# A change to a kernel

A Trainium2 kernel in raw Bass. Each change is traced through the code before it is run; then its result is given, and at the end why.

## The inputs

The reference program's inputs, by name, type and shape:

~~~text
L0_attn_x: float32 [8, 512, 128]
L0_attn_ln1_g: float32 [128]
L0_attn_ln1_b: float32 [128]
L0_attn_Wq: float32 [128, 1024]
L0_attn_Wk: float32 [128, 1024]
L0_attn_Wv: float32 [128, 1024]
L0_attn_Wo: float32 [1024, 128]
L0_attn_ln2_g: float32 [128]
L0_attn_ln2_b: float32 [128]
L0_attn_Wf1: float32 [128, 512]
L0_attn_Wf2: float32 [512, 128]
L0_ffn_gate_w: float32 [128, 8]
L0_ffn_gate_b: float32 [8]
L0_ffn_w1: float32 [8, 128, 512]
L0_ffn_b1: float32 [8, 512]
L0_ffn_w2: float32 [8, 512, 128]
L0_ffn_b2: float32 [8, 128]
~~~

## The kernel

This version passes the check below. Parts that the changes do not touch are left out, as marked.

~~~python
from contextlib import ExitStack
import concourse.bass as bass
from concourse import mybir
F32 = mybir.dt.float32
F32R = mybir.dt.float32r
BF16 = mybir.dt.bfloat16
U32 = mybir.dt.uint32
I32 = mybir.dt.int32
ALU = mybir.AluOpType
ACT = mybir.ActivationFunctionType
AX = mybir.AxisListType
P = 128
B, T, D = 8, 512, 128
CH = T // P
H, DH = 16, 64
PAIRS = H // 2
DV1 = DH + 1
NF = 4
F = NF * P
E = 8
TOKENS = B * T
EPS_LN = 1e-5
EPS_DEN = 1e-6
WIDE = 2 * P
REGION = TOKENS + WIDE
PAIR_ROWS = 2 * TOKENS
ROW = 132
TILES = 39
RING = 8
YRING = 6
EARLY = 17
DUMMY = TILES - PAIR_ROWS // WIDE
PAD_DEST = PAIR_ROWS
DUMMY_DEST = PAD_DEST + E * WIDE
WORK = 19
RESULTS = DUMMY_DEST + E * WIDE
TWO_ROWS = 2 * T * (B - 2)
SETTLED = TWO_ROWS // WIDE + E - 1
UNITS = [(b, 0, CH) for b in range(B - 2)] + [(b, c, CH // 2) for b in (B - 2, B - 1) for c in (0, CH // 2)]
TURN = list(range(10))
BY_PE = list(range(2, 10))
READ = 8
def build(nc, x_d, ln1_g, ln1_b, wq_d, wk_d, wv_d, wo_d, ln2_g, ln2_b, wf1_d, wf2_d,
          gate_w, gate_b, w1_d, b1_d, w2_d, b2_d, out_d):
    rows_d = nc.dram_tensor("routed_rows", (E * REGION + DUMMY * WIDE, ROW), F32, kind="Internal").ap()
    res_d = nc.dram_tensor("expert_results", (RESULTS, D), F32, kind="Internal").ap()
    x3_d = nc.dram_tensor("moe_input", (TOKENS, D), F32, kind="Internal").ap()
    with ExitStack() as ctx:
        def sb(name, shape, dt=F32):
            return ctx.enter_context(nc.sbuf_tensor(name, shape, dt))
        def sem(name):
            return ctx.enter_context(nc.semaphore(name))
        wq = [sb(f"wq_{k}", [P, H * DH], F32R) for k in ("hi", "lo")]
        wk = [sb(f"wk_{k}", [P, H * DH], F32R) for k in ("hi", "lo")]
        wv = [sb(f"wv_{k}", [P, H * DH], F32R) for k in ("hi", "lo")]
        wo = [sb(f"wo_{k}", [P, PAIRS * D], F32R) for k in ("hi", "lo")]
        wf1 = [sb(f"wf1_{k}", [P, F], F32R) for k in ("hi", "lo")]
        wf2 = [sb(f"wf2_{k}", [P, F], F32R) for k in ("hi", "lo")]
# ... lines 59 to 66 left out
        before = sb("before", [P, P], BF16)
# ... lines 68 to 76 left out
        PARTS = [(0, 0, P), (1, 0, P), (2, 0, 512), (0, P, 1024), (1, P, 1024), (2, 512, 1024)]
# ... lines 78 to 85 left out
        def take(n, back=None):
            if back is not None:
                spot[0] = back
            a = spot[0]
            spot[0] += n
            return work[:, a:a + n]
        def chunks(ap):
            return ap.rearrange("p (c d) -> p c d", c=CH)
# ... lines 94 to 119 left out
        MS = TOKENS // WIDE
        gt32 = take(E * MS).rearrange("p (e m) -> p e m", e=E)
        REST = TILES - EARLY
        le = take(EARLY * E, ring_end).rearrange("p (t e) -> p t e", e=E)
        assert SETTLED + RING == TILES and spot[0] <= 11 * T
        le2 = take(REST * 2 * E, 12 * T).rearrange("p (t e) -> p t e", e=2 * E)
        assert spot[0] <= 13 * T
# ... lines 127 to 184 left out
        def ps(name, n):
            return ctx.enter_context(nc.psum_tensor(name, [P, n * 512], F32))
# ... lines 187 to 199 left out
        q_mm, k_mm, v_mm, sc_mm, kt_mm, u_mm, o_mm, ot_mm, wo_mm = (
            sem(n) for n in ("q_mm", "k_mm", "v_mm", "sc_mm", "kt_mm", "u_mm", "o_mm", "ot_mm", "wo_mm"))
        q_relu, q_exp, k_relu, k_exp, v_sb, kt_sb, ot_hi, yT_sb = (
            sem(n) for n in ("q_relu", "q_exp", "k_relu", "k_exp", "v_sb", "kt_sb", "ot_hi", "yT_sb"))
        q_phi, k_phi, a_msk, s_part, s_sb, o_den, o_sb, ot_lo = (
            sem(n) for n in ("q_phi", "k_phi", "a_msk", "s_part", "s_sb", "o_den", "o_sb", "ot_lo"))
        ln_st, ln_mv, ln_ve, ln_r, ln_x = ([sem(f"{a}{n}") for n in range(3)]
                                           for a in ("ln_st", "ln_mv", "ln_ve", "ln_r", "ln_x"))
# ... lines 208 to 225 left out
        def x_of(b):
            return x_d[bass.ds(b, 1), :, :].rearrange("o (c p) d -> p (o c) d", p=P)
        CST_ALL = 14
        PLAN_ROWS = 13
        PLAN_EARLY = PLAN_ROWS + 4
        PLAN_CLASSES = PLAN_EARLY + 5
        PLAN_PADS = PLAN_CLASSES + 2
        PLAN_DONE = PLAN_PADS + 16
        HALF = NF // 2
        TP_STEPS = 4
        RK_STEPS = 5
        def applied(u):
            return sum(UNITS[v][2] for v in TURN[:TURN.index(u) + 1])
        def unit_rows(u):
            ub, c, n = UNITS[u]
            return xc[:, ub, c:c + n, :]
        def unit_pairs(u, k):
            ub, c, n = UNITS[u]
            return z[ub][:, c:c + n, k, :]
        def unit_bank(u):
            bk = (bkB, bkY, bkF, bkC, bkE, bkA, bkH, bkG)[BY_PE.index(u)]
            n = UNITS[u][2]
            return bk[:, 0:n * P].rearrange("p (c d) -> p c d", c=n)
        def apart(eng):
            eng.wait_ge(nh_set, 1)
        block = ctx.enter_context(nc.Block())
        @block.sync
        def _(sp):
# ... lines 254 to 259 left out
            def load_xln(b):
                sp.wait_ge(f1_mm, b)
                sp.dma_start(xln, x_of(b)).then_inc(ld_xln, 16)
            def sequence(b):
                if b > 0:
                    sp.wait_ge(xx_sb, b)
                    sp.dma_start(xres, x_of(b)).then_inc(ld_xres, 16)
                if b + 2 < B:
                    load_xln(b + 2)
                if b + 2 < E:
                    sp.wait_ge(w1lo, b + 1)
                    sp.dma_start(stage[:, b % 2, :], w1_d[b + 2]).then_inc(ld_stage[b % 2], 16)
                if b > 0:
                    store_x3(b - 1)
            def store_x3(b):
                sp.wait_ge(ln_x[2], b + 1)
                sp.dma_start(x3_d[bass.ds(b * T, T), :].rearrange("(c p) d -> p c d", p=P),
                             routed[:, :, 0, 0:D]).then_inc(x3_st, 16)
# ... lines 278 to 289 left out
            def load_tile(t):
                n = t % RING
                at = sp.value_load(tile_r[0:1, t:t + 1], min_val=0, max_val=E * REGION + (DUMMY - 1) * WIDE)
                if t >= RING:
                    sp.wait_ge(res_st[n], 32 * (t // RING))
                sp.dma_start(xg[n], rows_d[bass.ds(at, WIDE), :].rearrange("(p k) w -> p k w", k=2)
                             ).then_inc(ld_xg[n], 16)
# ... lines 297 to 299 left out
            sp.wait_ge(sct, 16 * 2 * CH * (B - 2))
            sp.wait_ge(k_phi, PAIRS * B)
            for t in range(EARLY - 1):
                load_tile(t)
# ... lines 304 to 317 left out
            def load_unit(u):
                b, c, n = UNITS[u]
                at = 2 * (b * T + c * P)
                sp.dma_start(z[b][:, c:c + n, :, :], res_d[at:at + 2 * n * P, :].rearrange(
                    "(c p k) d -> p c k d", p=P, k=2)).then_inc(ld_z[u], 16)
            def store_unit(u):
                b, c, n = UNITS[u]
                sp.wait_ge(c_out, applied(u))
                sp.dma_start(out_d[b, c * P:(c + n) * P, :].rearrange("(c p) d -> p c d", p=P),
                             unit_rows(u)).then_inc(out_st, 16)
# ... lines 328 to 337 left out
        def _(pe):
            def split3(out, w, wcols, m, mcols, first=True, last=True):
                pe.matmul(out, w[0][:, wcols], m[0][:, mcols], start=first, stop=False)
                pe.matmul(out, w[1][:, wcols], m[0][:, mcols], start=False, stop=False)
                return pe.matmul(out, w[0][:, wcols], m[1][:, mcols], start=False, stop=last)
            def blk(c, n=P):
                return slice(c * n, (c + 1) * n)
            ALLT = slice(0, T)
            def turn(out, src):
                for c in range(CH):
                    mm = pe.transpose(out[:, blk(c)], src(c), ident[:, :])
                return mm
            def q_proj(par, p):
                split3(bkA[:, :], wq, blk(p), hT[par], ALLT).then_inc(q_mm, 1)
            def k_proj(par, p):
                split3(bkB[:, :], wk, blk(p), hT[par], ALLT).then_inc(k_mm, 1)
            def v_proj(par, half, c, bk=bkE):
                h, out = hT[par], bk[:, :]
                pe.matmul(out, h[0][:, blk(c)], wv[0][:, blk(half, 512)], start=True, stop=False)
                pe.matmul(out, h[1][:, blk(c)], wv[0][:, blk(half, 512)], start=False, stop=False)
                pe.matmul(out, h[0][:, blk(c)], wv[1][:, blk(half, 512)], start=False, stop=True).then_inc(v_mm, 1)
            def front_t(b):
                pe.wait_ge(ln_x[0], b + 1)
                turn(bkB, lambda c: xln[:, c, :]).then_inc(f1_mm, 1)
            def otr(g):
                pe.wait_ge(o_sb, g + 1)
                turn(bkF, lambda c: on[:, c, :]).then_inc(ot_mm, 1)
            def wo_acc(g):
                p = g % PAIRS
                pe.wait_ge(ot_lo, g + 1)
                if p == 0 and g > 0:
                    pe.wait_ge(yT_sb, g // PAIRS)
                split3(bkY[:, :], wo, blk(p), oT, ALLT, first=(p == 0), last=(p == PAIRS - 1)).then_inc(wo_mm, 1)
            def y_t(b, out):
                pe.wait_ge(yT_sb, b + 1)
                turn(out, lambda c: colT[:, blk(c)]).then_inc(yt_mm, 1)
            def h2_t(b, out):
                pe.wait_ge(ln_x[1], b + 1)
                turn(out, lambda c: x1[:, c, :]).then_inc(h2_mm, 1)
            def ffn1(b, f, out):
                if f == 0:
                    pe.wait_ge(h2_lo, b + 1)
                split3(out[:, :], wf1, blk(f), h2T, ALLT).then_inc(ff1_mm, 1)
            def ffn2(b, out):
                for f in range(NF):
                    pe.wait_ge(g_lo, b * NF + f + 1)
                    g = [gT[0][:, f, :], gT[1][:, f, :]]
                    mm = split3(out[:, :], wf2, blk(f), g, ALLT, first=(f == 0), last=(f == NF - 1))
                mm.then_inc(ff2_mm, 1)
            def y2_t(b, out):
                pe.wait_ge(y2_sb, b + 1)
                turn(out, lambda c: colT[:, blk(c)]).then_inc(y2_mm, 1)
            def x3_t(b, out):
                pe.wait_ge(ln_x[2], b + 1)
                turn(out, lambda c: routed[:, c, 0, 0:D]).then_inc(x3_mm, 1)
            def gate(b, out):
                pe.wait_ge(x3T_sb, b + 1)
                for c in range(CH):
                    mm = pe.matmul(out[:, blk(c, E)], colT[:, blk(c)], gw[:, :], start=True, stop=True)
                mm.then_inc(gate_mm, 1)
            def ranks(b, out):
                pe.wait_ge(tp, (b + 1) * TP_STEPS)
                flat = chosen[:, :, :].rearrange("p c e -> p (c e)")
                pe.matmul(out[:, 0:CH * E], before[:, :], flat, start=True, stop=False)
                for c in range(1, CH):
                    pe.matmul(out[:, c * E:CH * E], ones_b[:, :], flat[:, 0:(CH - c) * E], start=False,
                              stop=(c == CH - 1))
                for c in range(CH):
                    mm = pe.matmul(out[:, CH * E:(CH + 1) * E], ones_b[:, :], chosen[:, c, :], start=(c == 0),
                                   stop=(c == CH - 1))
                mm.then_inc(rank_mm, 1)
            HEADS = [slice(h * DH, (h + 1) * DH) for h in range(2)]
            def columns(g):
                b, p = g // PAIRS, g % PAIRS
                pe.wait_ge(kt_sb, g + 1)
                pe.wait_ge(v_sb, 2 * CH * b + (CH if p < PAIRS // 2 else 2 * CH))
                for c in range(CH - 1):
                    for h, hs in enumerate(HEADS):
                        mm = pe.matmul(bkC[hs, blk(c, DV1)], ktok[:, c, hs],
                                       va[:, c, 2 * p + h, :], start=True, stop=True)
                mm.then_inc(u_mm, 1)
                pe.wait_ge(a_msk, g + 1)
                for c in range(CH):
                    for h in range(2):
                        for rows in HEADS:
                            pe.matmul((bkG, bkH)[h][rows, blk(c, DV1)], am[h][:, c, rows],
                                      va[:, c, 2 * p + h, :], start=(c == 0), stop=False)
            def across(g):
                cur = g % 2
                pe.wait_ge(s_sb, g + 1)
                for c in range(1, CH):
                    if c == 2 and g + 1 < B * PAIRS:
                        pe.wait_ge(v_sb, min(CH + g + 1, 2 * CH * B))
                    for n, rows in enumerate(HEADS):
                        for h, hs in enumerate(HEADS):
                            mm = pe.matmul((bkG, bkH)[h][rows, blk(c, DV1)], qT[cur][hs, blk(2 * c + n, DH)],
                                           state[hs, c - 1, :], start=False, stop=(c == CH - 1))
                mm.then_inc(o_mm, 1)
            def scores(g):
                cur = g % 2
                for c in range(CH):
                    for n, rows in enumerate(HEADS):
                        for h, hs in enumerate(HEADS):
                            mm = pe.matmul((bkE, bkF)[h][rows, blk(c)], kT[cur][hs, blk(2 * c + n, DH)],
                                           qT[cur][hs, blk(c)], start=True, stop=True)
                mm.then_inc(sc_mm, 1)
            def keys_t(g):
                for c in range(CH - 1):
                    mm = pe.transpose(bkC[:, blk(c)], kT[g % 2][:, blk(c)], ident[:, :])
                mm.then_inc(kt_mm, 1)
            def a_free(g):
                pe.wait_ge(q_phi, min(g + 2, B * PAIRS))
            def b_free(g):
                pe.wait_ge(k_phi, min(g + 2, B * PAIRS))
            def step(b, p):
                g = b * PAIRS + p
                first, last = b == 0, b == B - 1
                nxt = g + 1 < B * PAIRS
                npar, np_ = (g + 1) // PAIRS % 2, (g + 1) % PAIRS
                if g > 0:
                    columns(g - 1)
                    if p == 2 and not first:
                        a_free(g - 1)
                        y_t(b - 1, bkA)
                    if p == 3 and not last:
                        b_free(g - 1)
                        front_t(b + 1)
                    across(g - 1)
                if g == 0:
                    pe.wait_ge(k_phi, 1)
                if g > 1:
                    pe.wait_ge(ot_lo, g - 1)
                if p == 4 and not first:
                    pe.wait_ge(gelu_sb, b * NF)
                scores(g)
                if p != 3:
                    keys_t(g)
                if not first:
                    if p == 3:
                        h2_t(b - 1, bkC)
                    if p == 5:
                        y2_t(b - 1, bkB)
                    if p == 6:
                        x3_t(b - 1, bkB)
                if p == 1 and g > 1:
                    wo_acc(g - 2)
                if nxt:
                    a_read = {2: [(x1_sb, b)], 5: [(y2_sb, b)], 7: [(lg_sb, b)]}.get(p, [])
                    if p == 0 and b > 1:
                        a_read = [(cnt_sb, b)]
                    for what, count in a_read:
                        if not first:
                            pe.wait_ge(what, count)
                    if g == 0:
                        pe.wait_ge(wlo, 5)
                    q_proj(npar, np_)
                if p in (5, 6):
                    wo_acc(g - 2)
                if nxt:
                    if p == 3 and not last:
                        pe.wait_ge(h32_sb, b + 2)
                    b_read = {5: [(s3_sb, b)], 6: [(x3T_sb, b)]}.get(p, [])
                    for what, count in b_read:
                        if not first:
                            pe.wait_ge(what, count)
                    k_proj(npar, np_)
                if g == 2:
                    pe.wait_ge(wof_lo, 1)
                if g > 1 and p not in (1, 5, 6):
                    wo_acc(g - 2)
                if p == 3:
                    if not first:
                        pe.wait_ge(h232_sb, b)
                    keys_t(g)
                pe.wait_ge(a_msk, g + 1)
                if g == 0:
                    pe.wait_ge(wlo, 6)
                if p < CH:
                    v_proj(b % 2, 1, p)
                elif not last:
                    pe.wait_ge(h_lo, b + 2)
                    v_proj(1 - b % 2, 0, p - CH)
                if g > 0:
                    otr(g - 1)
                if not first:
                    if p == 3:
                        a_free(g)
                        ffn1(b - 1, 0, bkA)
                        b_free(g)
                        ffn1(b - 1, 1, bkB)
                        pe.wait_ge(v_sb, CH + g + 1)
                        ffn1(b - 1, 2, bkE)
                        pe.wait_ge(ot_lo, g)
                        ffn1(b - 1, 3, bkF)
                    if p == 4:
                        a_free(g)
                        ffn2(b - 1, bkA)
                    if p == 6:
                        a_free(g)
                        gate(b - 1, bkA)
                    if p == 7 and not last:
                        a_free(g)
                        ranks(b - 1, bkA)
            pe.wait_ge(cst, 2)
            front_t(0)
            pe.wait_ge(cst, CST_ALL)
            pe.wait_ge(h_lo, 1)
            pe.wait_ge(wlo, 1)
            q_proj(0, 0)
            pe.wait_ge(wlo, 2)
            k_proj(0, 0)
            pe.wait_ge(wlo, 3)
            for c in range(CH):
                v_proj(0, 0, c, (bkC, bkE, bkF, bkG)[c])
            pe.wait_ge(v_sb, CH)
            for b in range(B):
                for p in range(PAIRS):
                    step(b, p)
            X, L, Y, R, S = bank[0], bank[2:4], bank[5:7], bank[1], bank[7]
            def expert(t):
                return pe.value_load(tile_e[0:1, t:t + 1], min_val=0, max_val=E - 1)
            def rows_t(t):
                n = t % RING
                if t >= 1:
                    pe.wait_ge(xt_lo, t)
                pe.wait_ge(ld_xg[n], 16 * (t // RING + 1))
                for k in range(2):
                    mm = pe.transpose(X[:, blk(k)], xg[n][:, k, 0:D], ident[:, :])
                mm.then_inc(xt_mm, 1)
            def layer1(t):
                pe.wait_ge(w1_now_hi, t + 1)
                pe.wait_ge(w1_now_lo, t + 1)
                pe.wait_ge(xt_lo, t + 1)
                a = xT[t % 2]
                for f in range(NF):
                    if t >= 1 and f % HALF == 0:
                        pe.wait_ge((ht_a, ht_v)[f // HALF], t)
                    out = L[f // 2][:, blk(f % 2, WIDE)]
                    split3(out, w1_now[t % 2], blk(f), a, slice(0, WIDE)).then_inc(l1_mm, 1)
# ... lines 577 to 590 left out
            def unit_sum(u):
                pe.wait_ge(ld_z[u], 16)
                out = unit_bank(u)
                pe.matmul(out, ident[:, :], unit_pairs(u, 0), start=True, stop=False)
                pe.matmul(out, ident[:, :], unit_pairs(u, 1), start=False, stop=False)
                pe.matmul(out, ident[:, :], unit_rows(u), start=False, stop=True).then_inc(c_mm, 1)
            b = B - 1
            def ffn1_three():
                for f, bk in enumerate((bkF, R, S)):
                    ffn1(b, f, bk)
            def ffn1_last():
                pe.wait_ge(gelu_sb, b * NF + 1)
                ffn1(b, NF - 1, bkF)
            def x3_tail():
                pe.wait_ge(y2_sb, B)
                x3_t(b, R)
            def gate_tail():
                pe.wait_ge(s3_sb, B)
                gate(b, S)
            pe.wait_ge(plan, PLAN_ROWS)
            g_last = B * PAIRS - 1
            columns(g_last)
            e = {0: expert(0)}
            ranks(B - 2, bkB)
            wo_acc(g_last - 1)
            across(g_last)
            rows_t(0)
            otr(g_last)
# ... lines 619 to 674 left out
        def _(act):
            def copy(out, src):
                return act.activation(out, src, ACT.Copy)
            def y_copy(b):
                act.wait_ge(wo_mm, PAIRS * (b + 1))
                copy(colT, bkY[:, :]).then_inc(yT_sb, 1)
            def front_scale(b, reuse):
                act.wait_ge(f1_mm, b + 1)
                if reuse:
                    act.wait_ge(h_lo, b)
                act.activation(h32, bkB[:, :], ACT.Identity, bias=cols[:, 1:2], scale=cols[:, 0:1]).then_inc(h32_sb, 1)
            def front_high(b, par):
                act.wait_ge(h32_sb, b + 1)
                copy(hT[par][0][:, :], h32).then_inc(h_hi, 1)
            def scale2(b, src):
                act.wait_ge(h2_mm, b + 1)
                act.activation(h232, src[:, :], ACT.Identity, bias=cols[:, 3:4], scale=cols[:, 2:3]).then_inc(h232_sb, 1)
            def h2_copy(b):
                act.wait_ge(h232_sb, b + 1)
                copy(h2T[0][:, :], h232).then_inc(h2_hi, 1)
            def gelus(b, fs, banks):
                for f in fs:
                    act.wait_ge(ff1_mm, b * NF + f + 1)
                    act.activation(g32[f], banks[f][:, :], ACT.Gelu).then_inc(gelu_sb, 1)
            def exp_table():
                act.activation(probe[:, 1:2], probe[:, 0:1], ACT.Exp)
            def y2_copy(b, src):
                act.wait_ge(ff2_mm, b + 1)
                copy(colT, src[:, :]).then_inc(y2_sb, 1)
            def x3_copy(b, src):
                act.wait_ge(x3_mm, b + 1)
                copy(colT, src[:, :]).then_inc(x3T_sb, 1)
            def gate_exp(b):
                act.wait_ge(lg_st, 2 * (b + 1))
                act.activation(pe_[:, :, :], lg[:, :, :], ACT.Exp).then_inc(ex_sb, 1)
            def ot_high(g):
                act.wait_ge(ot_mm, g + 1)
                copy(oT[0][:, :], bkF[:, :]).then_inc(ot_hi, 1)
            def ktok_copy(g):
                act.wait_ge(kt_mm, g + 1)
                copy(ktok[:, 0:CH - 1, :], bkC[:, 0:(CH - 1) * P].rearrange("p (c d) -> p c d", c=CH - 1)
                     ).then_inc(kt_sb, 1)
            def w1_high(e):
                act.wait_ge(ld_stage[e % 2], 16 * (e // 2 + 2))
                copy(w1[0][:, e * F:(e + 1) * F], stage[:, e % 2, :]).then_inc(w1hi, 1)
            def q_exps(g):
                act.wait_ge(q_mm, g + 1)
                act.activation(e_q, bkA[:, :], ACT.Relu, scale=-1.0).then_inc(q_relu, 1)
                act.wait_ge(q_relu, g + 1)
                act.activation(e_q, e_q, ACT.Exp, scale=-1.0).then_inc(q_exp, 1)
            def k_exps(g):
                act.wait_ge(k_mm, g + 1)
                act.activation(e_k, bkB[:, :], ACT.Relu, scale=-1.0).then_inc(k_relu, 1)
                act.wait_ge(k_relu, g + 1)
                act.activation(e_k, e_k, ACT.Exp, scale=-1.0).then_inc(k_exp, 1)
            def v_copy(n, half, c, bk=bkE):
                act.wait_ge(v_mm, n)
                copy(va[:, c, half * 8:(half + 1) * 8, 0:DH],
                     bk[:, :].rearrange("p (h j) -> p h j", h=8)).then_inc(v_sb, 1)
            def step(b, p):
                g = b * PAIRS + p
                first, last = b == 0, b == B - 1
                nxt = g + 1 < B * PAIRS
                if not first:
                    if p == 4:
# ... lines 740 to 745 left out
                    if p == 7:
                        gate_exp(b - 1)
                if p == 3 and not last:
                    front_scale(b + 1, True)
                    front_high(b + 1, 1 - b % 2)
                if p != 3:
                    ktok_copy(g)
                if p == 1 and not first:
                    y_copy(b - 1)
                if p == 3 and not first:
                    scale2(b - 1, bkC)
                if nxt:
                    q_exps(g + 1)
                if p == 3 and not first:
                    h2_copy(b - 1)
                if nxt:
# ... lines 762 to 770 left out
                if p == 3:
                    ktok_copy(g)
                if last and p >= CH:
                    act.wait_ge(plan, PLAN_ROWS)
                    for t in (2 * (p - CH), 2 * (p - CH) + 1):
                        e[t] = expert(t)
            e = {}
            def expert(t):
                return act.value_load(tile_e[0:1, t:t + 1], min_val=0, max_val=E - 1)
# ... lines 780 to 783 left out
            act.dma_start(cols[:, 3:4], ln2_b.rearrange("(p o) -> p o", o=1)).then_inc(ld_gate, 16)
            act.dma_start(w_in[3].rearrange("p (t n) -> p t n", t=PAIRS),
                          wo_d.rearrange("(t p) n -> p t n", p=P)).then_inc(ld_wo, 16)
            act.dma_start(gw[:], gate_w).then_inc(ld_gate, 16)
            act.dma_start(gb[:], gate_b.partition_broadcast(P)).then_inc(ld_gate, 16)
            def part_high(n):
                m, a, z_ = PARTS[n]
                copy((wq, wk, wv)[m][0][:, a:z_], w_in[m][:, a:z_]).then_inc(whi, 1)
# ... lines 792 to 809 left out
            for b in range(B):
                for p in range(PAIRS):
                    step(b, p)
            X, L, R, S = bank[0], bank[2:4], bank[1], bank[7]
            b = B - 1
            def rows_hi(t):
                if t >= 2:
                    act.wait_ge(l1_mm, NF * (t - 1))
                act.wait_ge(xt_mm, t + 1)
                copy(xT[t % 2][0][:, :], X[:, 0:WIDE]).then_inc(xt_hi, 1)
            def hidden_relu(t):
                act.wait_ge(l1_mm, NF * t + HALF)
                for f in range(HALF):
                    ins = act.activation(hTe[t % 2][:, f, :], L[0][:, f * WIDE:(f + 1) * WIDE], ACT.Relu,
                                         bias=b1_cols[:, bass.ds(e[t] * NF + f, 1)])
                ins.then_inc(ht_a, 1)
            def w1_stage(t):
                if t >= 2:
                    act.wait_ge(l1_mm, NF * (t - 1))
                copy(w1_now[t % 2][1][:, :], w1[1][:, bass.ds(e[t] * F, F)]).then_inc(w1_now_lo, 1)
                if READ <= t + 1 < TILES and t + 1 != EARLY:
                    e[t + 1] = expert(t + 1)
            def weigh(t):
                n = t % RING
                act.wait_ge(yb_sb, t + 1)
                if t >= YRING:
                    act.wait_ge(res_st[(t - YRING) % RING], 32 * ((t - YRING) // RING + 1))
                for k in range(2):
                    ins = act.activation(yw[t % YRING][:, k, :], yb[t % 2][:, k, :], ACT.Copy, scale=xg[n][:, k, D + 1:D + 2])
                ins.then_inc(yw_sb, 1)
            def h2_tail():
                scale2(b, S)
                h2_copy(b)
            def apply(u):
                rows = unit_rows(u)
                src = unit_bank(u) if u in BY_PE else rows
                act.wait_ge(c_nm, TURN.index(u) + 1)
                for c in range(UNITS[u][2]):
                    act.activation(rows[:, c, :], src[:, c, :], ACT.Identity, bias=u_nmr[:, u, c:c + 1],
                                   scale=u_rs[:, u, c:c + 1]).then_inc(c_out, 1)
            def load_x3(i):
                act.dma_start(xc[:, i, :, :], x3_d[i * T:(i + 1) * T, :].rearrange("(c p) d -> p c d", p=P)
                              ).then_inc(ld_x3, 16)
# ... lines 853 to 855 left out
            rows_hi(0)
            ot_high(B * PAIRS - 1)
            rows_hi(1)
            act.wait_ge(ld_w2_b1, 32)
# ... lines 860 to 924 left out
        def _(dve):
            e = {}
            def expert(t):
                return dve.value_load(tile_e[0:1, t:t + 1], min_val=0, max_val=E - 1)
            def f32(ap):
                return ap.bitcast(F32)
            def low(out, whole, high):
                return dve.tensor_tensor(out, whole, f32(high), ALU.subtract)
            def ln_stats(k, src, i):
                for c in range(CH):
                    ins = dve.bn_stats(stats[k][:, c, :], src[:, c, :])
                ins.then_inc(ln_st[k], 1)
                apart(dve)
                dve.wait_ge(ln_st[k], i + 1)
                for c in range(CH):
                    ins = dve.bn_aggr(mv[k][:, c, :], stats[k][:, c, :])
                ins.then_inc(ln_mv[k], 1)
            def ln_apply(k, out, src, i):
                dve.wait_ge(ln_r[k], i + 1)
                for c in range(CH):
                    ins = dve.tensor_scalar(out(c), src[:, c, :], mv[k][:, c, 0:1], rstd[k][:, c:c + 1],
                                            ALU.subtract, ALU.mult)
                ins.then_inc(ln_x[k], 1)
            def bank_chunks(bk):
                return bk[:, :].rearrange("p (c d) -> p c d", c=CH)
            def front_stats(b):
                dve.wait_ge(ld_xln, 16 * (b + 1))
                ln_stats(0, xln, b)
            def front_apply(b):
                ln_apply(0, lambda c: xln[:, c, :], xln, b)
            def front_low(b, par):
                dve.wait_ge(h_hi, b + 1)
                dve.wait_ge(h32_sb, b + 1)
                low(hT[par][1][:, :], h32, hT[par][0][:, :]).then_inc(h_lo, 1)
            def residual1(b, src):
                dve.wait_ge(yt_mm, b + 1)
                dve.wait_ge(ld_xres, 16 * (b + 1))
                dve.tensor_tensor(x1, bank_chunks(src), xres, ALU.add).then_inc(x1_sb, 1)
            def stats1(b):
                dve.wait_ge(x1_sb, b + 1)
                ln_stats(1, x1, b)
            def norm2(b):
                dve.wait_ge(xx_sb, b + 1)
                ln_apply(1, lambda c: x1[:, c, :], x1, b)
            def low2(b):
                dve.wait_ge(h2_hi, b + 1)
                dve.wait_ge(h232_sb, b + 1)
                low(h2T[1][:, :], h232, h2T[0][:, :]).then_inc(h2_lo, 1)
            def g_high(b, fs):
                for f in fs:
                    dve.wait_ge(gelu_sb, b * NF + f + 1)
                    dve.tensor_copy(gT[0][:, f, :], g32[f]).then_inc(g_hi, 1)
            def residual2(b, src):
                dve.wait_ge(y2_mm, b + 1)
                dve.tensor_tensor(xx1, bank_chunks(src), xx1, ALU.add).then_inc(s3_sb, 1)
            def stats2(b):
                dve.wait_ge(s3_sb, b + 1)
                ln_stats(2, xx1, b)
            def norm3(b):
                ln_apply(2, lambda c: routed[:, c, 0, 0:D], xx1, b)
            def logits(b, src):
                dve.wait_ge(gate_mm, b + 1)
                dve.tensor_tensor(lg[:, :, :], src[:, 0:CH * E].rearrange("p (c e) -> p c e", c=CH),
                                  gb[:, :].unsqueeze(1).broadcast_to([P, CH, E]), ALU.add
                                  ).then_inc(lg_sb, 1)
                dve.wait_ge(lg_sb, b + 1)
                dve.tensor_reduce(lmax[:, :], lg[:, :, :], AX.X, ALU.max).then_inc(lg_st, 1)
                dve.wait_ge(lg_st, 2 * b + 1)
                dve.tensor_tensor(lg[:, :, :], lg[:, :, :], lmax[:, :].unsqueeze(2).broadcast_to([P, CH, E]),
                                  ALU.subtract).then_inc(lg_st, 1)
# ... lines 995 to 997 left out
                for c in range(CH):
                    ins = dve.max(top[:, c, :], pe_[:, c, :])
                ins.then_inc(tp, 1)
                apart(dve)
                dve.wait_ge(tp, TP_STEPS * b + 1)
                for c in range(CH):
                    ins = dve.max_index(topi[:, c, :], top[:, c, :], pe_[:, c, :])
                dve.tensor_tensor(wsum[:, :], top[:, :, 0], top[:, :, 1], ALU.add).then_inc(tp, 1)
                dve.wait_ge(tp, TP_STEPS * b + 2)
                dve.reciprocal(wsum[:, :], wsum[:, :])
                for k in range(2):
                    ins = dve.tensor_tensor(onehot[:, k, :, :],
                                            topi[:, :, k:k + 1].broadcast_to([P, CH, E]),
                                            iota_e[:, :].unsqueeze(1).broadcast_to([P, CH, E]), ALU.is_equal)
                ins.then_inc(tp, 1)
                dve.wait_ge(tp, TP_STEPS * b + 3)
                dve.tensor_tensor(routed[:, :, :, D + 1], top[:, :, 0:2],
                                  wsum[:, :].unsqueeze(2).broadcast_to([P, CH, 2]), ALU.mult)
                dve.tensor_tensor(chosen[:, :, :], onehot[:, 0, :, :], onehot[:, 1, :, :], ALU.add).then_inc(tp, 1)
            def place(b, src):
                dve.wait_ge(rank_mm, b + 1)
                dve.tensor_tensor(rank[:, :, :], src[:, 0:CH * E].rearrange("p (c e) -> p c e", c=CH),
                                  base[:, :].unsqueeze(1).broadcast_to([P, CH, E]), ALU.add).then_inc(rk, 1)
                dve.tensor_copy(routed[:, :, :, D].bitcast(U32), dest[:, :, :]).then_inc(rk, 1)
                dve.wait_ge(rk, RK_STEPS * b + 1)
                dve.tensor_tensor(base[:, :], src[:, CH * E:(CH + 1) * E], base[:, :], ALU.add).then_inc(cnt_sb, 1)
                dve.tensor_tensor(prod[:, :, :, :], onehot[:, :, :, :],
                                  rank[:, :, :].unsqueeze(1).broadcast_to([P, 2, CH, E]), ALU.mult).then_inc(rk, 1)
                dve.wait_ge(rk, RK_STEPS * b + 2)
                dve.tensor_scalar(dest[:, :, :], dest[:, :, :], float(2 * T), None, ALU.add).then_inc(rk, 1)
                dve.wait_ge(rk, RK_STEPS * b + 3)
                dve.tensor_reduce(slot_f[:, :, :], prod[:, :, :, :], AX.X, ALU.add).then_inc(rk, 1)
                dve.wait_ge(rk, RK_STEPS * b + 5)
                dve.tensor_copy(slot[:, :, :], slot_f[:, :, :]).then_inc(rt_sb, 1)
            def phi(out, pre, e):
                return dve.scalar_tensor_tensor(out=out, in0=pre[:, :], scalar=0.0, in1=e, op0=ALU.max, op1=ALU.add)
            def q_phis(g, gp):
                dve.wait_ge(q_exp, g + 1)
                phi(qT[gp], bkA, e_q).then_inc(q_phi, 1)
            def k_phis(g, gp):
                dve.wait_ge(k_exp, g + 1)
                phi(kT[gp], bkB, e_k).then_inc(k_phi, 1)
            def ot_low(g):
                dve.wait_ge(ot_hi, g + 1)
                low(oT[1][:, :], bkF[:, :], oT[0][:, :]).then_inc(ot_lo, 1)
            def mask(g):
                dve.wait_ge(sc_mm, g + 1)
                dve.tensor_tensor(am_all, sc_banks.rearrange("p (x s) -> p x s", s=P),
                                  causal[:, :].unsqueeze(1).broadcast_to([P, 2 * CH, P]), ALU.mult).then_inc(a_msk, 1)
            def normalise(g):
                dve.wait_ge(o_mm, g + 1)
                o4 = o_banks.rearrange("p (h x) -> p h x", h=2)[:, :, 0:CH * DV1].rearrange(
                    "p h (c j) -> p h c j", c=CH)
                den4 = den[:, :].rearrange("p (h c) -> p h c", h=2)
                dve.tensor_scalar(den4, o4[:, :, :, DH], EPS_DEN, None, ALU.max).then_inc(o_den, 1)
                dve.wait_ge(o_den, 2 * g + 1)
                dve.reciprocal(rden[:, :], den[:, :]).then_inc(o_den, 1)
                dve.wait_ge(o_den, 2 * g + 2)
                dve.tensor_tensor(on.rearrange("p c (h j) -> p h c j", h=2), o4[:, :, :, 0:DH],
                                  rden[:, :].rearrange("p (h c) -> p h c", h=2).unsqueeze(3).broadcast_to(
                                      [P, 2, CH, DH]), ALU.mult).then_inc(o_sb, 1)
            def states(g):
                dve.wait_ge(u_mm, g + 1)
                for c in range(CH - 1):
                    u = bkC[:, c * DV1:(c + 1) * DV1]
                    if c == 0:
                        ins = dve.tensor_copy(state[:, 0, :], u)
                    else:
                        ins = dve.tensor_tensor(state[:, c, :], u, state[:, c - 1, :], ALU.add)
                    if c < CH - 2:
                        ins.then_inc(s_part, 1)
                        dve.wait_ge(s_part, 2 * g + c + 1)
                ins.then_inc(s_sb, 1)
            def w1_low(e):
                dve.wait_ge(w1hi, e + 1)
                low(w1[1][:, e * F:(e + 1) * F], stage[:, e % 2, :], w1[0][:, e * F:(e + 1) * F]).then_inc(w1lo, 1)
            def step(b, p):
                g = b * PAIRS + p
                first, last = b == 0, b == B - 1
                nxt = g + 1 < B * PAIRS
                if g > 0:
                    states(g - 1)
                if g > 1 and p != 4:
                    ot_low(g - 2)
                if not first:
                    if p == 0 and b > 1:
                        place(b - 2, bkA)
                    if p == 2:
                        residual1(b - 1, bkA)
                    if p == 3:
                        norm2(b - 1)
                    if p == 4:
                        g_high(b - 1, (0, 1))
                    if p == 6:
                        norm3(b - 1)
                    if p == 7:
                        logits(b - 1, bkA)
                if g > 0:
                    normalise(g - 1)
                mask(g)
                if last:
                    if p == 0:
                        plan_full_tiles()
                    if p == 1:
                        plan_experts()
                    if p == 3:
                        plan_rows()
                    if p >= CH:
                        for t in (2 * (p - CH), 2 * (p - CH) + 1):
                            e[t] = expert(t)
                    if p == 6:
                        plan_bounds()
                if not first:
                    if p == 5:
                        residual2(b - 1, bkB)
                        stats2(b - 1)
                    if p == 7:
                        top2(b - 1)
                    if p == 2:
                        stats1(b - 1)
                    if p == 4:
                        g_high(b - 1, (2, 3))
                if p == 0 and first:
                    front_stats(1)
                if p == 4 and first:
                    w1_low(b)
                if p == 5 and first:
                    front_stats(2)
                if p == 1 and not last:
                    front_apply(b + 1)
                if nxt:
                    q_phis(g + 1, (g + 1) % 2)
                if p == 3 and not first:
                    low2(b - 1)
                if nxt:
                    k_phis(g + 1, (g + 1) % 2)
                if p == 3 and not last:
                    front_low(b + 1, 1 - b % 2)
                if p == 3:
                    ot_low(g - 1)
                if p == 4 and not first:
                    w1_low(b)
                    if b + 2 < B:
                        front_stats(b + 2)
            planned = [0]
            def then(ins):
                planned[0] += 1
                ins.then_inc(plan, 1)
                dve.wait_ge(plan, planned[0])
            def tiles_by_expert(rows, out):
                then(dve.tensor_tensor(gt32[:, :, :], rows[:, :].unsqueeze(2).broadcast_to([P, E, MS]),
                                       m32[:, :].unsqueeze(1).broadcast_to([P, E, MS]), ALU.is_gt))
                then(dve.tensor_reduce(out, gt32[:, :, :], AX.X, ALU.add))
            def experts_of(lt, n, upto, weight):
                eb = [P, n, upto.shape[-1]]
                then(dve.tensor_tensor(lt, upto.unsqueeze(1).broadcast_to(eb),
                                       tidx[:, 0:n].unsqueeze(2).broadcast_to(eb), ALU.is_le))
                then(dve.tensor_reduce(en[:, 0:n], lt, AX.X, ALU.add))
                then(dve.tensor_tensor(lt, lt, weight.unsqueeze(1).broadcast_to(eb), ALU.mult))
            def rows_of(lt, at, n):
                then(dve.tensor_reduce(cx[:, 0:n], lt, AX.X, ALU.add))
                then(dve.tensor_tensor(cx[:, 0:n], tidx[:, 0:n], cx[:, 0:n], ALU.subtract))
                if at > 0:
                    then(dve.tensor_scalar(cx[:, 0:n], cx[:, 0:n], start[:, 0:1], float(WIDE), ALU.add, ALU.mult))
                    then(dve.tensor_scalar(second[:, 0:n], en[:, 0:n], float(E), -float(E), ALU.is_ge, ALU.mult))
                    then(dve.tensor_tensor(en[:, 0:n], en[:, 0:n], second[:, 0:n], ALU.add))
                else:
                    then(dve.tensor_scalar(cx[:, 0:n], cx[:, 0:n], float(WIDE), None, ALU.mult))
                then(dve.scalar_tensor_tensor(out=tile_r[:, at:at + n], in0=en[:, 0:n], scalar=float(REGION),
                                              in1=cx[:, 0:n], op0=ALU.mult, op1=ALU.add))
                then(dve.tensor_scalar(tile_e[:, at:at + n], en[:, 0:n], float(E - 1), None, ALU.min))
            def plan_full_tiles():
                then(dve.scalar_tensor_tensor(out=cnt6[:, :], in0=iota_e[:, :], scalar=-float(REGION), in1=base[:, :],
                                              op0=ALU.mult, op1=ALU.add))
                then(dve.tensor_scalar(cnt[:, :], cnt6[:, :], -float(WIDE - 1), None, ALU.add))
                tiles_by_expert(cnt, nt[:, :])
                then(dve.tensor_tensor_scan(ntc[:, :], one_e[:, 0:E], nt[:, :], 0.0, ALU.mult, ALU.add))
            def plan_experts():
                experts_of(le, EARLY, ntc[:, :], nt[:, :])
            def plan_rows():
                rows_of(le, 0, EARLY)
                assert planned[0] == PLAN_ROWS
            def plan_bounds():
                then(dve.tensor_tensor(low_c[:, :], ntc[:, :], nt[:, :], ALU.subtract))
                then(dve.tensor_scalar(low_c[:, :], low_c[:, :], float(EARLY), None, ALU.min))
                then(dve.tensor_scalar(high_c[:, :], ntc[:, :], float(EARLY), None, ALU.min))
                then(dve.tensor_tensor(start[:, 0:E], high_c[:, :], low_c[:, :], ALU.subtract))
                assert planned[0] == PLAN_EARLY
            def plan_classes():
                tiles_by_expert(cnt6, start[:, E:2 * E])
                then(dve.tensor_tensor(nt2[:, 0:E], start[:, E:2 * E], start[:, 0:E], ALU.subtract))
                then(dve.tensor_tensor(step2[:, 0:E], start[:, E:2 * E], start[:, 0:E], ALU.subtract))
                then(dve.tensor_tensor(step2[:, :], start[:, 1:2 * E + 1], start[:, 0:2 * E], ALU.subtract))
                assert planned[0] == PLAN_CLASSES
            def plan_counts():
                then(dve.scalar_tensor_tensor(out=cnt[:, :], in0=iota_e[:, :], scalar=-float(REGION), in1=base[:, :],
                                              op0=ALU.mult, op1=ALU.add))
                tiles_by_expert(cnt, nt[:, :])
                then(dve.tensor_tensor(nt2[:, E:2 * E], nt[:, :], start[:, E:2 * E], ALU.subtract))
                then(dve.tensor_tensor_scan(ntc2[:, :], one_e[:, :], nt2[:, :], 0.0, ALU.mult, ALU.add))
                then(dve.tensor_tensor(step2[:, :], nt2[:, :], step2[:, :], ALU.subtract))
            def fill_padding():
                then(dve.tensor_copy(pads[:, :, :, D].bitcast(U32), padf[:, 0:E, :]))
            def plan_padding():
                then(dve.tensor_scalar(padi[:, :], base[:, :], pcol[:, 0:1], None, ALU.add))
                assert planned[0] == PLAN_PADS, planned
# ... lines 1204 to 1208 left out
            def part_low(n):
                m, a, z_ = PARTS[n]
                dve.wait_ge(whi, n + 1)
                w = (wq, wk, wv)[m]
                low(w[1][:, a:z_], w_in[m][:, a:z_], w[0][:, a:z_]).then_inc(wlo, 1)
            def v_first(c, bk):
                dve.wait_ge(v_mm, c + 1)
                dve.tensor_copy(va[:, c, 0:8, 0:DH], bk[:, :].rearrange("p (h j) -> p h j", h=8)).then_inc(v_sb, 1)
            front_stats(0)
            front_apply(0)
# ... lines 1219 to 1231 left out
            for b in range(B):
                for p in range(PAIRS):
                    step(b, p)
            X, L, Y, R, S = bank[0], bank[2:4], bank[5:7], bank[1], bank[7]
            b = B - 1
            def rows_lo(t):
                dve.wait_ge(xt_hi, t + 1)
                low(xT[t % 2][1][:, :], X[:, 0:WIDE], xT[t % 2][0][:, :]).then_inc(xt_lo, 1)
            def w1_stage(t):
                if t >= 2:
                    dve.wait_ge(l1_mm, NF * (t - 1))
                dve.tensor_copy(w1_now[t % 2][0][:, :], w1[0][:, bass.ds(e[t] * F, F)]).then_inc(w1_now_hi, 1)
                if READ <= t + 1 < TILES and t + 1 != EARLY:
                    e[t + 1] = expert(t + 1)
            def hidden_relu(t):
                dve.wait_ge(l1_mm, NF * (t + 1))
                for f in range(HALF, NF):
                    ins = dve.tensor_scalar(hTe[t % 2][:, f, :], L[1][:, (f - HALF) * WIDE:(f - HALF + 1) * WIDE],
                                            b1_cols[:, bass.ds(e[t] * NF + f, 1)], 0.0, ALU.add, ALU.max)
                ins.then_inc(ht_v, 1)
            def bias2(t):
                if t >= 2:
                    dve.wait_ge(yw_sb, t - 1)
                dve.wait_ge(l2_mm, t + 1)
                dve.tensor_tensor(yb[t % 2], Y[t % 2][:, 0:2 * D].rearrange("p (k d) -> p k d", k=2),
                                  b2_rows[:, bass.ds(e[t] * D, D)].unsqueeze(1).broadcast_to([P, 2, D]), ALU.add
                                  ).then_inc(yb_sb, 1)
            def residual1_tail():
                residual1(b, R)
                stats1(b)
            def g_parts(f):
                dve.wait_ge(gelu_sb, b * NF + f + 1)
                dve.tensor_copy(gT[0][:, f, :], g32[f]).then_inc(g_hi, 1)
                dve.wait_ge(g_hi, b * NF + f + 1)
                low(gT[1][:, f, :], g32[f], gT[0][:, f, :]).then_inc(g_lo, 1)
            def residual2_tail():
                residual2(b, S)
                stats2(b)
            def unit_first(u):
                dve.wait_ge(ld_z[u], 16)
                dve.tensor_tensor(unit_rows(u), unit_rows(u), unit_pairs(u, 0), ALU.add).then_inc(z_sum, 1)
            def unit_second(u, nth):
                dve.wait_ge(z_sum, nth)
                dve.tensor_tensor(unit_rows(u), unit_rows(u), unit_pairs(u, 1), ALU.add).then_inc(c_sb, 1)
                dve.wait_ge(c_sb, nth)
# ... lines 1277 to 1292 left out
            def unit_shift(u):
                n = UNITS[u][2]
                dve.wait_ge(c_r, TURN.index(u) + 1)
                dve.scalar_tensor_tensor(out=u_nmr[:, u, 0:n], in0=u_mv[:, u, 0:n, 0], scalar=-1.0, in1=u_rs[:, u, 0:n],
                                         op0=ALU.mult, op1=ALU.mult).then_inc(c_nm, 1)
            g_last = B * PAIRS - 1
            ot_low(g_last - 1)
            states(g_last)
            normalise(g_last)
# ... lines 1302 to 1304 left out
            rows_lo(0)
            ot_low(g_last)
            w1_stage(1)
            rows_lo(1)
# ... lines 1309 to 1397 left out
        def _(pool):
            def count(v):
                return v if isinstance(v, int) else pool.snap(pool.to_reg(v))
            def rstds(k, i):
                nth = count(i + 1)
                apart(pool)
                pool.wait_ge(ln_mv[k], nth)
                pool.tensor_scalar(ve[k][:, :], mv[k][:, :, 1], EPS_LN, 1.0, ALU.add, ALU.mult).then_inc(ln_ve[k], 1)
                apart(pool)
                pool.wait_ge(ln_ve[k], nth)
                pool.tensor_tensor(rstd[k][:, :], ve[k][:, :], neg_half[:, :], ALU.pow).then_inc(ln_r[k], 1)
            def twice(b):
                nth = count(b + 1)
                apart(pool)
                pool.wait_ge(x1_sb, nth)
                pool.tensor_tensor(xx1, x1, xres, ALU.add).then_inc(xx_sb, 1)
            def duplicate(b):
                nth = count(b + 1)
                apart(pool)
                pool.wait_ge(ln_x[2], nth)
                pool.tensor_copy(routed[:, :, 1, 0:D], routed[:, :, 0, 0:D]).then_inc(dup_sb, 1)
            def g_low(b, fs):
                for f in fs:
                    pool.wait_ge(g_hi, b * NF + f + 1)
                    pool.tensor_tensor(gT[1][:, f, :], g32[f], gT[0][:, f, :].bitcast(F32), ALU.subtract
                                       ).then_inc(g_lo, 1)
            def scatter_chunk(b, c):
                if c == 0:
                    apart(pool)
                    pool.wait_ge(rt_sb, b + 1)
                    pool.wait_ge(dup_sb, b + 1)
                for k in range(2):
                    pool.indirect_dma_start(rows_d, bass.IndirectOffsetOnAxis(slot[:, k, c:c + 1], 0),
                                            routed[:, c, k, :], None).then_inc(sct, 16)
            def routed_free(b):
                pool.wait_ge(sct, 2 * CH * 16 * b)
                pool.wait_ge(x3_st, 16 * b)
            pool.wait_ge(nh_set, 1)
            n = [0]
            def then(ins, wait=True):
                n[0] += 1
                ins.then_inc(cst, 1)
                if wait:
                    pool.wait_ge(cst, n[0])
# ... lines 1442 to 1468 left out
            def split_rest(n, w, src):
                pool.tensor_copy(w[0][:, :], src).then_inc(wof_hi, 1)
                pool.wait_ge(wof_hi, n + 1)
                pool.tensor_tensor(w[1][:, :], src, w[0][:, :].bitcast(F32), ALU.subtract).then_inc(wof_lo, 1)
# ... lines 1473 to 1476 left out
            def sequence(b):
                def paced(c):
                    if b > 1:
                        pool.wait_ge(sc_mm, b * PAIRS + c + 1)
                        scatter_chunk(b - 2, c)
                paced(0)
# ... lines 1483 to 1502 left out
            def store(t):
                n = t % RING
                apart(pool)
                pool.wait_ge(yw_sb, t + 1)
                for k in range(2):
                    pool.indirect_dma_start(res_d, bass.IndirectOffsetOnAxis(xg[n][:, k, D:D + 1].bitcast(U32), 0),
                                            yw[t % YRING][:, k, :], None).then_inc(res_st[n], 16)
            b = B - 1
            def scatter_two(bs, c):
                scatter_chunk(bs, c)
                scatter_chunk(bs, c + 1)
            def unit_rstd(u):
                n, nth = UNITS[u][2], TURN.index(u) + 1
                apart(pool)
                pool.wait_ge(c_ve, nth)
                pool.tensor_tensor(u_rs[:, u, 0:n], u_ve[:, u, 0:n], neg_half[:, 0:n], ALU.pow).then_inc(c_r, 1)
# ... lines 1519 to 1540 left out
_INS = ["L0_attn_x", "L0_attn_ln1_g", "L0_attn_ln1_b", "L0_attn_Wq", "L0_attn_Wk", "L0_attn_Wv", "L0_attn_Wo",
        "L0_attn_ln2_g", "L0_attn_ln2_b", "L0_attn_Wf1", "L0_attn_Wf2", "L0_ffn_gate_w", "L0_ffn_gate_b",
        "L0_ffn_w1", "L0_ffn_b1", "L0_ffn_w2", "L0_ffn_b2"]
def kernel(**inputs):
# ... lines 1545 to 1549 left out
    for name in _INS:
        a = np.ascontiguousarray(inputs[name])
        arrays[f"in_{name}"] = a
        args.append(nc.dram_tensor(f"in_{name}", a.shape, mybir.dt.from_np(a.dtype), kind="ExternalInput").ap())
    args.append(nc.dram_tensor("out", (B, T, D), F32, kind="ExternalOutput").ap())
# ... lines 1555 to 1558 left out
~~~

## The check

Each version is built for the chip and then run in the instruction-level simulator with its race detector on. The run must end, and the outputs must be finite and agree with the reference within bounds. A version can fail by a data race, a semaphore race, a deadlock, NaN or inf, wrong values, a read of memory that it has not written, or a refusal by the build. The simulator fills memory that was never written with NaN and refuses most reads of bytes that still belong to an earlier tile. The race detector takes semaphore waits and drains, with what follows from them, as order. Queue order serves between TensorE's matmuls and transposes, except in the row-tile case below; on another engine it does not order a compute instruction's write after an earlier compute instruction's read, whatever the distance. It also counts as data races, when nothing orders them, two engines on one PSUM bank and 32-partition quadrant, reads included; two matmuls from different row tiles of one tiling mode into one bank and quadrant; and two Pool instructions in which different Q7 cores both read or both write the same 16 partitions, the cores being counted from each operand's start partition. A wait on an engine's compute instruction covers its earlier compute instructions. Most reads of SBUF or PSUM bytes last written under another tensor's name are refused, padding included.

## Change 1, to the kernel above

~~~diff
--- before.py
+++ after.py
@@ -426,8 +426,6 @@
                 cur = g % 2
                 pe.wait_ge(s_sb, g + 1)
                 for c in range(1, CH):
-                    if c == 2 and g + 1 < B * PAIRS:
-                        pe.wait_ge(v_sb, min(CH + g + 1, 2 * CH * B))
                     for n, rows in enumerate(HEADS):
                         for h, hs in enumerate(HEADS):
                             mm = pe.matmul((bkG, bkH)[h][rows, blk(c, DV1)], qT[cur][hs, blk(2 * c + n, DH)],
@@ -462,14 +460,16 @@
                     if p == 3 and not last:
                         b_free(g - 1)
                         front_t(b + 1)
-                    across(g - 1)
-                if g == 0:
-                    pe.wait_ge(k_phi, 1)
+                pe.wait_ge(k_phi, g + 1)
+                if g > 0:
+                    pe.wait_ge(v_sb, CH + g)
                 if g > 1:
                     pe.wait_ge(ot_lo, g - 1)
                 if p == 4 and not first:
                     pe.wait_ge(gelu_sb, b * NF)
                 scores(g)
+                if g > 0:
+                    across(g - 1)
                 if p != 3:
                     keys_t(g)
                 if not first:
@@ -1075,10 +1075,10 @@
                 g = b * PAIRS + p
                 first, last = b == 0, b == B - 1
                 nxt = g + 1 < B * PAIRS
+                if g > 1 and p != 4:
+                    ot_low(g - 2)
                 if g > 0:
                     states(g - 1)
-                if g > 1 and p != 4:
-                    ot_low(g - 2)
                 if not first:
                     if p == 0 and b > 1:
                         place(b - 2, bkA)
@@ -1092,9 +1092,9 @@
                         norm3(b - 1)
                     if p == 7:
                         logits(b - 1, bkA)
+                mask(g)
                 if g > 0:
                     normalise(g - 1)
-                mask(g)
                 if last:
                     if p == 0:
                         plan_full_tiles()
~~~

### Trace

1. Hunks in order.
 - `across`: drops `pe.wait_ge(v_sb, min(CH + g + 1, 2 * CH * B))`.
 - PE `step`: `scores(g)` (bkE, bkF) now precedes `across(g-1)` (bkG, bkH). New waits are `k_phi, g + 1` and `v_sb, CH + g`; the g == 0 wait on `k_phi` folds into the first.
 - DVE `step`, first hunk: `ot_low(g-2)` (bkF, oT) moves ahead of `states(g-1)` (bkC, `state`).
 - DVE `step`, second hunk: `mask(g)` (bkE, bkF, `am`) moves ahead of `normalise(g-1)` (bkG, bkH, `on`).

2. Are the operands of `scores(g)` ready? It reads kT and qT at `g % 2`. `k_phis(g)` ends DVE step g-1 and brings `k_phi` to g+1; `q_phis(g)` precedes it on DVE. The old cover was `s_sb` inside `across`; the new `pe.wait_ge(k_phi, g + 1)` replaces it. At g=63 it asks 64 = PAIRS*B, which is reached.

3. Can `scores(g)` hit a reader of bkE or bkF? `mask(g-1)` is covered by `a_msk, g` in `columns(g-1)`. `ot_low(g-2)` is covered by `ot_lo, g - 1`; for p=4 it ran at p=3 as `ot_low(g-1)`. The GELU reads of bkE and bkF are covered by `gelu_sb, b * NF`. The copy of v out of bkE depends on `v_sb`, counted in step 7.

4. Does moving `mask` expose bkG/bkH? `columns(g-1)` overwrites them after `a_msk, g`. That wait used to cover `normalise(g-2)`, since it preceded `mask(g-1)`; now it follows it. But PE step g-1 ends with `otr(g-2)`, whose `pe.wait_ge(o_sb, g + 1)` asks for g-1, the last increment of `normalise(g-2)`. That line orders the read before the overwrite. For g=5: `otr(3)` waits for 4, then `columns(4)` writes.

5. Other reuse:
 - `am`: `mask(g)` waits `sc_mm` g+1, issued after `columns(g-1)`; the Trainium skill says matmuls complete in program order.
 - qT: `q_phis(g+1)` writes the half that `across(g-1)` reads, but follows `normalise(g-1)`, which waits `o_mm` g.
 - `on`: `normalise(g-1)` waits `o_mm` g, which follows `otr(g-2)`.
 - bkC: `keys_t(g)` still follows `across(g-1)` and its `s_sb, g`.

 All are ordered.

6. Can the new DVE order make a cycle? `ot_low(g-2)` needs `ot_high(g-2)`, whose place in ACT `step` is left out. PE already waited `ot_lo, g - 1` before `scores(g)`, hence before `kt_mm` g+1. That `ot_high` therefore had to run before `ktok_copy(g)`, and the move adds no dependence on step g. `mask(g)` needs `scores(g)`, which needs neither `states(g-1)` nor `normalise(g-1)`; `across(g-1)` needs `states(g-1)`, which is earlier on DVE. No cycle here.

7. Is the count `v_sb, CH + g` always reachable? The prologue runs four `v_proj`, giving 4. Each step adds one: `if p < CH` one for the second half, `elif not last` one for the next batch.
 - At g=1 the wait asks 5, and step 0 gave the fifth.
 - At g=30 it asks 34; 4 + 30 are issued.
 - In the last batch (b=7, g=56 to 63) only p=0 to 3 call `v_proj`, so the total stops at 4 + 60 = 64 = 2 * CH * B after step 59.
 - At g=60 it asks 64, which is met.
 - At g=61 it asks 65, at g=62 66, at g=63 67.

8. Could something else raise `v_sb` past 64? The printed increments sit in `v_copy` and `v_first`, each waiting on `v_mm`, which reaches 64. The ACT calls of `v_copy` are partly left out, but the removed line capped its target with `min(CH + g + 1, 2 * CH * B)`, and `columns` never asks above 64. The new wait dropped that cap. No later producer is on the printed PE path, and PE itself, the source of `v_mm`, would be the engine standing still.

9. What stops then? At g=61 PE halts before `scores(61)`. DVE `mask(61)` waits for `sc_mm` 62, and ACT `ktok_copy(61)` for `kt_mm` 62. Nothing releases them.

10. Weighing: the reorderings of banks and buffers are closed by `otr`'s `o_sb` wait and the new `k_phi` wait, so no race is found before g=61. The uncapped `v_sb` count is unreachable on every schedule. The forecast is a hang in the last batch's step p=5.

Verdict before the run: it deadlocks (chance of passing: 4 in 100).

### Result

The version deadlocked.

~~~text
DeadlockException: Deadlock detected!
simulate(): machine quiescent with 16 timeline(s) still parked — deadlock:
  Core 0: PE is stuck at I-6288 (EventSemaphore, just before kernel.py:439): v_sb (Sem133) is 64 and must be >= 65
~~~

## Trying a fix

Steps 7 to 9 found this fault: `v_sb` 64 is the final 2 * CH * B, and 65 is CH + 61 from `pe.wait_ge(v_sb, CH + g)` at g=61. The early wait must stay, with its target capped as the removed line capped it.

~~~diff
--- before.py
+++ after.py
@@ -463,5 +463,5 @@
                 pe.wait_ge(k_phi, g + 1)
                 if g > 0:
-                    pe.wait_ge(v_sb, CH + g)
+                    pe.wait_ge(v_sb, min(CH + g, 2 * CH * B))
                 if g > 1:
                     pe.wait_ge(ot_lo, g - 1)
~~~

Up to g=60 the target is unchanged; for g=61 to 63 it stays at 64, which covers the last copy of v out of bkE. The other `v_sb` waits never exceed 64, and `k_phi` reaches its final 64. The remaining risk is a race hidden behind the hang in steps 61 to 63 or in the tail, where `mask` now precedes `normalise`. The `o_sb` wait in `otr` covers bkG and bkH there, so a pass is likely. Chance of passing: 91 in 100.

The patched version passed the check.

The run confirms that the cap ends the hang, and it ran the kept reorderings together over the last three steps and the tail without a fault; the patched version was not run on a chip. The patch cures the fault and gives up no part of the change. The try names the tail loosely: the swap of `mask` and `normalise` is in DVE `step`, and the tail meets it only where `columns(g_last)` writes bkG and bkH, after the `o_sb` wait of `otr(g_last - 1)` in step 63. No other printed place needs mending. No run tested any one reordering alone.

## Why change 1 failed

The deciding rule is that a wait for a count which its producers never make never ends. It comes from the code's own arithmetic. Before the change, `min(CH + g + 1, 2 * CH * B)` in `across` protected these lines by holding the target at the last increment. A chip would hang too: the Trainium skill's page on debugging hangs lists an unsatisfiable semaphore wait as a usual cause.

The trace in hindsight. Steps 7 and 9 hold and decided it, together with the conclusion of step 8. Steps 2 and 4 are loose in wording: at some p other work follows `k_phis(g)` and `otr(g-2)` in their steps, which leaves the claimed order unchanged. Step 8's search for other increments covers printed lines; every call of `v_copy` and `v_first` is left out, not just part of them, and the failing run's message settles the point. Step 6 inferred the place of `ot_high(g-2)`, whose call is left out. The patched version passes with every reordering kept, so the simulator finds no race or cycle in the new order of `scores`, `across`, `mask`, `normalise` and `ot_low`. The trace named no second fault, and none appeared.

To carry over. When a semaphore wait is moved and its target rewritten, count the total increments its producers ever make and compare it with the target on the last trips, above all where the old line carried a `min` cap.
